# A change to a kernel

A Trainium2 kernel in raw Bass. Each change is traced through the code before it is run; then its result is given, and at the end why.

## The inputs

From the reference program:

~~~python
kernel_name = 'mk_adj_ffn_d2_adj_r2_7ddf5a'
~~~

The reference program's inputs, by name, type and shape:

~~~text
x: float32 [3327, 256]
adj: float32 [3327, 3327]
L0_gnn_weight: float32 [256, 256]
L0_gnn_bias: float32 [256]
L0_gnn_node_w: float32 [256, 1]
L0_gnn_edge_w: float32 [256, 256]
L0_ffn_Wg: float32 [256, 8]
L0_ffn_bg: float32 [8]
L0_ffn_W1: float32 [8, 256, 512]
L0_ffn_W3: float32 [8, 256, 512]
L0_ffn_W2: float32 [8, 512, 256]
L1_gnn_W: float32 [256, 256]
L1_gnn_b: float32 [256]
L1_ffn_gate_w: float32 [8, 256]
L1_ffn_w1: float32 [8, 1024, 256]
L1_ffn_b1: float32 [8, 1024]
L1_ffn_w2: float32 [8, 256, 1024]
L1_ffn_b2: float32 [8, 256]
~~~

## The kernel

This version passes the check below. Parts that the changes do not touch are left out, as marked.

~~~python
import concourse.bass as bass
from concourse import mybir
from contextlib import ExitStack
F32 = mybir.dt.float32
F32R = mybir.dt.float32r
F16 = mybir.dt.float16
BF16 = mybir.dt.bfloat16
I32 = mybir.dt.int32
ALU = mybir.AluOpType
ACT = mybir.ActivationFunctionType
AX = mybir.AxisListType.X
RMAX = bass.bass_isa.ReduceOp.max
RADD = bass.bass_isa.ReduceOp.add
P = 128
N = 3327
T = (N + P - 1) // P
# ... lines 17 to 19 left out
D = 256
KD = D // P
EPS = 1e-5
BIG = 2.0 ** 100
CH = 512
CHUNKS = [(c, min(CH, NP - c)) for c in range(0, NP, CH)]
NC = len(CHUNKS)
GROUPS = [(g, min(4, T - g)) for g in range(0, T, 4)]
NG = len(GROUPS)
GROUP = 2
NT = T // GROUP
assert NT * GROUP == T and GROUP * D == CH
E = 8
H0 = 512
H1 = 1024
# ... lines 35 to 45 stand in the diff
        step(t, t // 2, t % 2, False, t == count - 1)
def each(eng, lo, hi, step):
    turns = (hi - lo) // 3
    if turns > 1:
        with eng.Fori(0, turns) as i:
            for j in range(3):
                step(i * 3 + (lo + j))
    else:
        turns = 0
    for t in range(lo + 3 * turns, hi):
        step(t)
def known(t):
    return isinstance(t, int)
class Chain:
    def __init__(self, eng, sem):
        self.eng, self.sem, self.n = eng, sem, 0
# ... lines 62 to 66 left out
    def __init__(self, nc, ctx, name):
        self.nc, self.ctx, self.name, self.sems = nc, ctx, name, []
        ctx.callback(self.end)
    def sb(self, name, shape, dt=F32):
        return self.ctx.enter_context(self.nc.sbuf_tensor(f"{self.name}_{name}", shape, dt))
    def sem(self, name):
        self.sems.append(self.nc.alloc_semaphore(f"{self.name}_{name}"))
        return self.sems[-1]
    def end(self):
        self.nc.clear_and_free_semaphores(self.sems)
        self.nc.all_engine_barrier()
# ... lines 78 to 82 left out
    base = (T - 1) * P
# ... lines 84 to 88 left out
    for lo, hi, (sem, n) in ((0, mid, arrived[0]), (mid, T - 1, arrived[1]), (T - 1, T, arrived[2])):
        dve.wait_ge(sem, n)
        each(dve, lo, hi, lambda t: dve.bn_stats(ST[:, t, :], X[:, t, :]).then_inc(link.sem, 1))
    link.n = start + T
    dve.wait_ge(link.sem, link.n)
def row_statistics(dve, link, ST, MV, var_ready, std_ready):
    me, qe, mo, qo = (ST[:, :, k] for k in (1, 2, 4, 5))
    mean, rstd, var, tmp = (MV[:, k, :] for k in range(4))
# ... lines 97 to 104 left out
    link(dve.reciprocal(rstd, tmp))
    link(dve.tensor_tensor(tmp, rstd, rstd, ALU.mult))
    link(dve.tensor_tensor(tmp, tmp, var, ALU.mult))
    link(dve.tensor_scalar(tmp, tmp, -0.5, 1.5, ALU.mult, ALU.add))
    link(dve.tensor_tensor(rstd, rstd, tmp, ALU.mult))
# ... lines 110 to 115 stand in the diff
        X = s.sb("x", [P, T, D])
        MV = s.sb("mean_var", [P, 4, T])
        XS = s.sb("normed", [P, 2, D])
        XT = s.sb("normed_t", [P, 2, KD, P])
        EW = s.sb("edge_w", [P, KD, D])
        WN = s.sb("weight_node", [P, KD, D + 1])
        ID = s.sb("identity", [P, P])
# ... lines 123 to 125 left out
        HT, SUP, NATT = a["HT"], a["SUP"], a["NATT"]
# ... lines 127 to 132 left out
        consts = s.sem("constants_ready")
        var_ready, std_ready = s.sem("variance_ready"), s.sem("std_ready")
        normed, transposed, xt_ready = s.sem("normed"), s.sem("transposed"), s.sem("xt_ready")
# ... lines 136 to 138 left out
        with nc.Block() as block:
# ... lines 140 to 167 left out
                def norm(t, slot, first):
                    if not first:
                        dve.wait_ge(transposed, t - 1)
                    dve.tensor_scalar(XS[:, slot, :], X[:, t, :], MV[:, 0, bass.ds(t, 1)], MV[:, 1, bass.ds(t, 1)],
                                      ALU.subtract, ALU.mult).then_inc(normed, 1)
                def step(t, uses, slot, first, last):
                    if not known(t) or t + 2 < T:
                        norm(t + 2, slot, False)
                    dve.wait_ge(hi_ready, t * 2 + 1)
                    dve.tensor_copy(NL[:, bass.ds(t, 1)], bank[2 + slot][:, D:D + 1])
                    dve.tensor_tensor(SUP[:, t, 1, :], bank[2 + slot][:, 0:D], SUP[:, t, 0, :].bitcast(F32), ALU.subtract).then_inc(lo_ready, 1)
                    dve.wait_ge(hi_ready, t * 2 + 2)
                    dve.tensor_tensor(HT[:, 1, :, bass.ds(t * P, P)],
                                      bank[4 + slot][:, 0:D].rearrange("p (k n) -> p k n", k=KD),
                                      HT[:, 0, :, bass.ds(t * P, P)].bitcast(F32), ALU.subtract).then_inc(lo_ready, 1)
# ... lines 183 to 202 left out
                def copy_t(t, slot, first):
                    act.wait_ge(transposed, t + 1)
                    if not first:
                        act.wait_ge(projected, t - 1)
                    act.copy(XT[:, slot, :, :], bank[slot][:, 0:D].rearrange("p (k n) -> p k n", k=KD)).then_inc(xt_ready, 1)
                def step(t, uses, slot, first, last):
                    if not last:
                        copy_t(t + 1, 1 - slot, first and slot == 0)
                    act.wait_ge(projected, t + 1)
                    act.copy(SUP[:, t, 0, :], bank[2 + slot][:, 0:D]).then_inc(hi_ready, 1)
                    act.copy(HT[:, 0, :, bass.ds(t * P, P)],
                             bank[4 + slot][:, 0:D].rearrange("p (k n) -> p k n", k=KD)).then_inc(hi_ready, 1)
# ... lines 215 to 219 left out
            def _(pe):
                def flip(t, slot, first):
                    pe.wait_ge(normed, t + 1)
                    if not first:
                        pe.wait_ge(xt_ready, t - 1)
                    for k in range(KD):
                        last = pe.transpose(bank[slot][:, k * P:(k + 1) * P], XS[:, slot, k * P:(k + 1) * P], ID[:])
                    last.then_inc(transposed, 1)
                def step(t, uses, slot, first, last):
# ... lines 229 to 237 left out
                    for f in range(KD):
                        for k in range(KD):
                            ins = pe.matmul(bank[4 + slot][:, f * P:(f + 1) * P], EW[:, k, f * P:(f + 1) * P],
                                            XT[:, slot, k, :], start=k == 0, stop=k == KD - 1)
                    ins.then_inc(projected, 1)
                pe.wait_ge(consts, 2)
                flip(0, 0, True)
# ... lines 245 to 251 stand in the diff
        ADJ = a["ADJ"]
        NEG = s.sb("mask", [P, 2, NP], BF16)
        SC = s.sb("scores", [P, 2, NP])
        HS = s.sb("h_tile", [P, 2, 2, KD, P], F32R)
        PT = s.sb("probs_t", [P, 2, 2, CH], F32R)
        ID = s.sb("identity", [P, P])
        XB = s.sb("x", [P, 2, D])
        XO = s.sb("x_out", [P, 2, D])
        BB = s.sb("bias", [P, D])
        MX = s.sb("max", [P, 2, NC])
        TAKER = s.sb("wait_taker", [P, 2, NC])
        SM = s.sb("small", [P, 2, 6])
        consts = s.sem("constants_ready")
# ... lines 265 to 267 left out
        x_in = [s.sem(f"x_loaded{i}") for i in range(2)]
# ... lines 269 to 272 left out
        max_ready, out_part, out_ready = s.sem("max_ready"), s.sem("out_part"), s.sem("out_ready")
        flipped, hi_ready, lo_ready = s.sem("probs_transposed"), s.sem("probs_hi"), s.sem("probs_lo")
# ... lines 275 to 281 stand in the diff
        def half(slot, g):
            return (slot + g) % 2
        with nc.Block() as block:
            @block.sync
            def _(sp):
                sp.wait_ge(edge, 1)
                sp.dma_start(BB[:], a["bias"].partition_broadcast(P)).then_inc(bias_in, 16)
                def store(t, slot):
                    sp.wait_ge(out_ready, t + 1)
                    sp.dma_start(rows(a["x1"], t), XO[:, slot, :]).then_inc(x_out[slot], 16)
                def step(t, uses, slot, first, last):
                    if not first:
                        sp.wait_ge(mask_ready, t - 1)
                    base = (T - 1) * P
                    tail = ((0, TAIL_A), (TAIL_A, TAIL))
                    if last:
                        for lo, hi in tail:
                            sp.dma_start(ADJ[lo:hi, slot, 0:N], a["adj"][base + lo:base + hi, :]).then_inc(adj_in[slot], 16)
                    elif not first:
# ... lines 301 to 314 stand in the diff
            def _(pool):
                pool.memset(ID[:], 0.0).then_inc(consts, 1)
                pool.wait_ge(consts, 1)
                pool.affine_select(out=ID[:], in_=ID[:], compare_op=ALU.not_equal, fill=1.0, base=0,
                                   pattern=[[-1, P]], channel_multiplier=1).then_inc(consts, 1)
                pool.memset(ADJ[:, :, N:NP], 0.0).then_inc(edge, 1)
                def step(t, uses, slot, first, last):
                    if not first:
                        pool.wait_ge(adj_in[slot], uses * 16 + (16 if last else 0))
                        pool.wait_ge(masked, (t - 1) * NC)
                        pool.wait_ge(mask_out[slot], uses * 16)
                    pool.tensor_copy(HS[:, slot, :, :, :].rearrange("p a k n -> p (a k) n"),
# ... lines 327 to 335 stand in the diff
                    act.wait_ge(neg_max, t + 1)
                    act.activation(SC[:, slot, :], SC[:, slot, :], ACT.Exp, bias=SM[:, slot, 0:1],
                                   accum_out=SM[:, slot, 1:2]).then_inc(exp_done, 1)
                    for g, (g0, gn) in enumerate(GROUPS):
                        act.wait_ge(flipped, t * NG + g + 1)
# ... lines 341 to 347 left out
            def _(dve):
                def rest(t, slot, groups):
                    for g in groups:
                        g0, gn = GROUPS[g]
                        dve.wait_ge(hi_ready, t * NG + g + 1)
                        dve.tensor_tensor(PT[:, half(slot, g), 1, 0:gn * P], bank[4 + half(slot, g)][:, 0:gn * P],
                                          PT[:, half(slot, g), 0, 0:gn * P].bitcast(F32), ALU.subtract).then_inc(lo_ready, 1)
                def score(t, slot, first, midway=None):
# ... lines 356 to 371 left out
                    dve.tensor_scalar(SM[:, slot, 0:1], SM[:, slot, 2:3], -1.0, None, ALU.mult).then_inc(neg_max, 1)
                def step(t, uses, slot, first, last):
                    if last:
# ... lines 375 to 381 stand in the diff
                    dve.scalar_tensor_tensor(SM[:, slot, 5:6], SM[:, slot, 4:5], SM[:, slot, 3:4],
                                             NATT[:, bass.ds(t, 1)], ALU.mult, ALU.mult).then_inc(factor, 1)
# ... lines 384 to 390 stand in the diff
                    dve.wait_ge(x_ready, t + 1)
                    dve.scalar_tensor_tensor(XO[:, slot, :], bank[6 + slot][:, D:2 * D], SM[:, slot, 5:6],
                                             XO[:, slot, :], ALU.mult, ALU.add).then_inc(out_part, 1)
                    dve.wait_ge(out_part, t + 1)
# ... lines 395 to 404 stand in the diff
                    pe.wait_ge(h_ready, t + 1)
                    for c, (c0, cn) in enumerate(CHUNKS):
# ... lines 407 to 413 left out
                        for n, (hs, hm) in enumerate(parts):
                            for k in range(KD):
                                ins = pe.matmul(bank[c % 4][:, 0:cn], HS[:, slot, hs, k, :], HT[:, hm, k, c0:c0 + cn],
                                                start=n == 0 and k == 0, stop=n == 2 and k == KD - 1)
                        ins.then_inc(qk_done, 1)
                def flip(t, slot, g, first):
                    g0, gn = GROUPS[g]
                    if not (first and slot == 0 and g < 2):
                        pe.wait_ge(lo_ready, t * NG + g - 1)
                    for j in range(gn):
                        ins = pe.transpose(bank[4 + half(slot, g)][:, j * P:(j + 1) * P],
                                           SC[:, slot, (g0 + j) * P:(g0 + j + 1) * P], ID[:])
                    ins.then_inc(flipped, 1)
# ... lines 427 to 456 left out
def combine(nc, a, bank, x_in, gates, x_out, parts):
    with ExitStack() as ctx:
        s = Stage(nc, ctx, "comb1" if parts is not None else "comb2")
        X = s.sb("x", [P, T, D])
        Y = s.sb("y", [P, 2, T, D])
        edges = [0, 3, 9, 15, 21, 24, T]
        spans = list(zip(edges[:-1], edges[1:]))
        y_loaded = [[s.sem(f"y{k}_loaded{i}") for i in range(len(spans))] for k in range(2)]
        x_loaded = [s.sem(f"x_loaded{i}") for i in range(len(spans))]
        gated = [s.sem(f"y{k}_gated") for k in range(2)]
# ... lines 467 to 469 left out
        var_ready, std_ready = s.sem("variance_ready"), s.sem("std_ready")
        normed, hi_ready = s.sem("normed"), s.sem("hi_ready")
        if parts is not None:
            MV = s.sb("mean_var", [P, 4, T])
        def by_tile(dram):
            return dram.rearrange("(t p) d -> p t d", p=P)
        with nc.Block() as block:
# ... lines 477 to 513 left out
                def rest(n):
                    lo, hi = spans[n]
                    dve.wait_ge(hi_ready, n + 1)
                    dve.tensor_tensor(parts[:, lo:hi, 1, :], Y[:, 0, lo:hi, :], parts[:, lo:hi, 0, :], ALU.subtract)
# ... lines 518 to 525 left out
            def _(act):
                for n, (lo, hi) in enumerate(spans):
                    for k in range(2):
                        act.wait_ge(y_loaded[k][n], 16)
                        each(act, lo, hi, lambda t: act.mul(Y[:, k, t, :], Y[:, k, t, :], gates[:, k, bass.ds(t, 1)]).then_inc(gated[k], 1))
                if parts is None:
                    return
                square_root(act, MV, var_ready, std_ready)
# ... lines 534 to 554 stand in the diff
        SCAN = [s.sb(f"scan{i}", [P, E, T]) for i in range(3)]
        EX = [s.sb(f"per_expert{i}", [P, E]) for i in range(4)]
        SL, SI, QI = s.sb("slot", [P, 2, T]), s.sb("slot_int", [P, 2, T], I32), s.sb("place_int", [P, 2, T], I32)
        SF, QF = s.sb("slot_tile", [P, 2, T], BF16), s.sb("slot_place", [P, 2, T], BF16)
        OQ, OS = s.sb("hot_place", [P, 2, 2, GROUP, P], BF16), s.sb("hot_tile", [P, 2, 2, GROUP, S], BF16)
# ... lines 560 to 604 stand in the diff
                                   pattern=[[-P, T]], channel_multiplier=-1).then_inc(consts, 1)
                small = dict(allow_small_or_imprecise_dtypes=True)
                pool.iota(IE[:], [[1, E]], base=0, channel_multiplier=0, **small).then_inc(consts, 1)
                pool.iota(IK[:], [[P, T]], base=0, channel_multiplier=0, **small).then_inc(consts, 1)
                pool.iota(IQ[:], [[1, P]], base=0, channel_multiplier=0, **small).then_inc(consts, 1)
                pool.iota(IS[:], [[1, S]], base=0, channel_multiplier=0, **small).then_inc(consts, 1)
                pool.iota(ROW[:], [[P, S]], base=PAIR_ROWS + 1, channel_multiplier=1, **small).then_inc(consts, 1)
                pool.iota(TILE[:], [[T, 2], [1, T]], base=0, channel_multiplier=0, **small).then_inc(consts, 1)
# ... lines 613 to 638 stand in the diff
                pe.matmul(bank[7][:, 0:T * E], ONES[:], used, start=True, stop=True).then_inc(counted, 1)
                def invert(t, uses, slot, first, last):
                    pe.wait_ge(hot_ready, t + 1)
                    for n in range(2 * GROUP):
                        k, j = divmod(n, GROUP)
                        ins = pe.matmul(bank[0][:, 0:2 * S], OQ[:, slot, k, j, :], OV[:, slot, k, j, :, :].rearrange("p v s -> p (v s)"),
                                        start=first and slot == 0 and n == 0, stop=last and n == 2 * GROUP - 1)
                    ins.then_inc(hot_used, 1)
# ... lines 647 to 680 stand in the diff
                    return v.unsqueeze(1).to_broadcast([P, T, E])
                A, B, C = (w[:] for w in W3D)
                m = [TOP[:, 0, :], TOP[:, 1, :]]
                rest = LG[:]
# ... lines 685 to 699 left out
                link(dve.tensor_tensor(r["gates"][:, 1, :], r["gates"][:, 0, :], TOP[:, 3, :], ALU.mult))
# ... lines 701 to 767 left out
                link(dve.tensor_scalar(v1, v0, NP + 0.5, -float(NP), ALU.is_gt, ALU.mult))
                link(dve.scalar_tensor_tensor(v2, v0, -1.0, v1, ALU.add, ALU.add))
                link(dve.tensor_scalar(v1, v2, 0.0, None, ALU.max))
                link(dve.tensor_copy(r["tok"][:], v1))
class Weights:
# ... lines 773 to 786 stand in the diff
            sp.dma_start(self.BO[:], self.b_out.partition_broadcast(P)).then_inc(self.b_loaded, 16)
def experts(nc, a, bank, name, w, H, r):
    gated = w.b_in is None
    KH = H // P
    HB = H // CH
    WIN = 2 * H if gated else H
    assert WIN == 2 * CH
    WI, WO = w.WI, w.WO
    with ExitStack() as ctx:
        s = Stage(nc, ctx, name)
        ID = s.sb("identity", [P, P])
        XG = s.sb("x_gathered", [P, 2, D])
        TAKER = s.sb("wait_taker", [P, 2, 2])
        ZERO = s.sb("zero", [NP - N, D])
        XT = s.sb("x_t", [P, 2, 2, KD, P], F32R)
# ... lines 802 to 805 left out
        DVE_TAKER = s.sb("dve_wait_taker", [P, 1])
# ... lines 807 to 809 left out
        consts = s.sem("identity_ready")
# ... lines 811 to 813 left out
        x_flipped, xt_hi, xt_ready = s.sem("x_transposed"), s.sem("xt_hi"), s.sem("xt_ready")
# ... lines 815 to 829 left out
        with nc.Block() as block:
# ... lines 831 to 861 left out
                def step(t, uses, slot, first, last):
                    if nxt := ahead(t, uses, slot, 2):
                        gather(*nxt)
                    if before := ahead(t, uses, slot, -1):
                        scatter(*before)
                    if last:
                        scatter(t, uses, slot)
# ... lines 869 to 917 left out
                def step(t, uses, slot, first, last):
                    flip_hidden(t, uses, slot)
                    if nxt := ahead(t, uses, slot, 1):
                        first_layer(*nxt)
                    if nxt := ahead(t, uses, slot, 2):
                        flip_x(*nxt)
                    second_layer(t, uses, slot)
# ... lines 925 to 958 left out
                def step(t, uses, slot, first, last):
                    hidden_out(t, uses, slot)
                    nxt = ahead(t, uses, slot, 1)
                    if gated and nxt:
                        silu(*nxt)
                    if nxt := ahead(t, uses, slot, 2):
                        copy_x(*nxt)
# ... lines 966 to 973 left out
            def _(dve):
# ... lines 975 to 1053 left out
                if not gated:
                    dve.wait_ge(w.b_loaded, 32)
                hidden(0, 0, 0)
                load_expert(1, 0)
# ... lines 1058 to 1064 stand in the diff
    with ExitStack() as ctx:
        s = Stage(nc, ctx, "nbr")
        NEG = s.sb("mask", [P, 2, NP], BF16)
        ID, IDF = s.sb("identity", [P, P], BF16), s.sb("identity_f32", [P, P])
        AT = s.sb("adj_t", [P, 2, 8 * P], F16)
        WT = s.sb("w_t", [P, KD, D])
        BB = s.sb("bias", [P, D])
        XB, XO = s.sb("x", [P, 2, D]), s.sb("x_out", [P, 2, D])
        AGH, AG = s.sb("sum_hi", [P, 2, D]), s.sb("sum", [P, 2, D])
        AGT = s.sb("sum_t", [P, 2, KD, P])
        PRE = s.sb("before_relu", [P, 2, D])
        consts, w_loaded = s.sem("identity_ready"), s.sem("w_loaded")
        mask_in = [s.sem(f"mask_loaded{i}") for i in range(2)]
        x_loaded = [s.sem(f"x_loaded{i}") for i in range(2)]
        x_stored = [s.sem(f"x_stored{i}") for i in range(2)]
        flipped, at_ready, used = s.sem("mask_transposed"), s.sem("adj_t_ready"), s.sem("group_multiplied")
# ... lines 1081 to 1087 stand in the diff
            def _(sp):
                def store(t, slot):
                    sp.wait_ge(x_ready, t + 1)
                    sp.dma_start(a["x3"][bass.ds(t * P, P), :], XO[:, slot, :]).then_inc(x_stored[slot], 16)
                def step(t, uses, slot, first, last):
# ... lines 1093 to 1104 stand in the diff
            def _(pool):
                for n, i in enumerate((ID, IDF)):
                    pool.memset(i[:], 0.0).then_inc(consts, 1)
# ... lines 1108 to 1113 stand in the diff
                    g0, gn = GS[g]
                    if g == 0:
                        pe.wait_ge(mask_in[slot], (uses + 1) * 16)
                    if not (first and slot == 0 and g < 2):
                        pe.wait_ge(at_ready if g % 2 == 0 else at_odd, t * (G // 2) + g // 2)
                    for j in range(gn):
                        ins = pe.transpose(bf[g % 2][:, j * P:(j + 1) * P], NEG[:, slot, (g0 + j) * P:(g0 + j + 1) * P], ID[:])
                    ins.then_inc(flipped, 1)
# ... lines 1122 to 1158 left out
                flip(0, 0, 0, 0, True)
                pe.wait_ge(w_loaded, 32)
                tiles(pe, T, step)
            @block.scalar
# ... lines 1163 to 1168 stand in the diff
                        act.wait_ge(used, t * G + g - 1)
                    w = GS[g][1] * P
# ... lines 1171 to 1193 left out
            def _(dve):
# ... lines 1195 to 1200 left out
                def add(t, slot, first):
# ... lines 1202 to 1204 left out
                    dve.tensor_tensor(AG[:, slot, :], bank[2 + slot][:, D:2 * D], AGH[:, slot, :], ALU.add).then_inc(ag_ready, 1)
                def finish(t, uses, slot, first):
                    dve.wait_ge(out_done, t + 1)
                    dve.tensor_tensor(PRE[:, slot, :], bank[6 + slot][:, 0:D], BB[:], ALU.add).then_inc(pre_ready, 1)
# ... lines 1209 to 1231 stand in the diff
        def dram(name, shape, dt=F32):
            return nc.dram_tensor(name, shape, dt, kind="Internal").ap()
        def routing(name, keep):
            t = lambda what, shape, dt: keep.enter_context(nc.sbuf_tensor(f"{name}_{what}", shape, dt))
            return dict(gates=t("gates", [P, 2, T], F32), tok=t("tok", [P, S], I32), dst=t("dst", [P, S], I32),
                        expert=t("expert", [P, S], I32))
        a = dict(x=x, adj=adj, weight=weight, bias=bias, node_w=node_w, edge_w=edge_w, w_t=w_t, b=b)
        a["mask"] = dram("mask", [T, P, NP], BF16)
        for name in ("x1", "x2", "x3", "xn"):
# ... lines 1241 to 1269 stand in the diff
        e, n, m = w.shape
        return np.ascontiguousarray(w.reshape(e, n // P, P, m).transpose(2, 1, 0, 3).reshape(P, n // P, e * m))
    w13 = np.concatenate([i["L0_ffn_W1"], i["L0_ffn_W3"]], axis=2)
    return dict(
        x=i["x"], adj=i["adj"], weight=i["L0_gnn_weight"], bias=i["L0_gnn_bias"], node_w=i["L0_gnn_node_w"],
        edge_w=i["L0_gnn_edge_w"], wg=blocks(i["L0_ffn_Wg"][None]), bg=i["L0_ffn_bg"], w13=blocks(w13),
        w2=blocks(i["L0_ffn_W2"]), w_t=blocks(i["L1_gnn_W"].T[None]), b=i["L1_gnn_b"],
        gate_t=blocks(i["L1_ffn_gate_w"].T[None]), w1_t=blocks(i["L1_ffn_w1"].transpose(0, 2, 1)),
        b1=i["L1_ffn_b1"].reshape(E * H1 // P, P).T, w2_t=blocks(i["L1_ffn_w2"].transpose(0, 2, 1)), b2=i["L1_ffn_b2"].reshape(-1))
# ... lines 1279 to 1284 left out
    for name, value in layout({k: np.asarray(v) for k, v in inputs.items()}).items():
        value = np.ascontiguousarray(value)
# ... lines 1287 to 1292 left out
~~~

## The check

Each version is built for the chip and then run in the instruction-level simulator with its race detector on. The run must end, and the outputs must be finite and agree with the reference within bounds. A version can fail by a data race, a semaphore race, a deadlock, NaN or inf, wrong values, a read of memory that it has not written, or a refusal by the build. The simulator fills memory that was never written with NaN and refuses most reads of bytes that still belong to an earlier tile.

## Change 1, to the kernel above

~~~diff
--- before.py
+++ after.py
@@ -35,11 +35,11 @@
 PAIRS = 2 * N
 S = (PAIRS - E) // P + E
 PAIR_ROWS = 2 * NP
-def tiles(eng, count, step):
+def tiles(eng, count, step, head=2):
     turns = (count - 2) // 2
-    step(0, 0, 0, True, False)
-    step(1, 0, 1, True, False)
-    with eng.Fori(1, turns) as i:
+    for t in range(head):
+        step(t, t // 2, t % 2, t < 2, False)
+    with eng.Fori(head // 2, turns) as i:
         step(i * 2, i, 0, False, False)
         step(i * 2 + 1, i, 1, False, False)
     for t in range(2 * turns, count):
@@ -110,6 +110,82 @@
 def square_root(act, MV, var_ready, std_ready):
     act.wait_ge(var_ready, 1)
     act.activation(MV[:, 3, :], MV[:, 2, :], ACT.Sqrt).then_inc(std_ready, 1)
+class Gate:
+    LN_STEPS = 8
+    PIECES = 4
+    def __init__(self, s, XO, gate_w, gate_b, LG, xn):
+        self.XO, self.gate_w, self.gate_b, self.LG, self.xn = XO, gate_w, gate_b, LG, xn
+        self.GW, self.GB = s.sb("gate_w", [P, E, D]), s.sb("gate_b", [P, E])
+        self.PR = s.sb("gate_products", [P, E, D])
+        self.XN = s.sb("x_normed", [P, 2, D])
+        self.ROW, self.MV = s.sb("row_sums", [P, 2, 6]), s.sb("mean_var", [P, 2, 2])
+        self.RS, self.POWER = s.sb("rstd", [P, 2, 4]), s.sb("minus_half", [P, 1])
+        self.LS = s.sb("logit_sums", [P, 2, E])
+        self.w_loaded, self.w_ready = s.sem("gate_w_loaded"), s.sem("gate_w_ready")
+        self.sums_ready, self.stats_ready = s.sem("row_sums_ready"), s.sem("row_stats_ready")
+        self.ln_step, self.normed = s.sem("norm_step"), s.sem("normed")
+        self.product_ready, self.reduced = s.sem("products_ready"), s.sem("products_reduced")
+        self.logits_ready = s.sem("logits_ready")
+        self.xn_stored = [s.sem(f"normed_stored{i}") for i in range(2)]
+    def load(self, act):
+        flat = self.gate_w.rearrange("p k e -> (p k e)")
+        act.dma_start(self.PR[:].rearrange("p e d -> p (e d)"), flat.partition_broadcast(P)).then_inc(self.w_loaded, 16)
+        if self.gate_b is not None:
+            act.dma_start(self.GB[:], self.gate_b.partition_broadcast(P)).then_inc(self.w_loaded, 16)
+    def prepare(self, pool):
+        pool.memset(self.POWER[:], -0.5).then_inc(self.w_ready, 1)
+        if self.gate_b is None:
+            pool.memset(self.GB[:], 0.0).then_inc(self.w_ready, 1)
+        pool.wait_ge(self.w_loaded, 16 if self.gate_b is None else 32)
+        raw = self.PR[:].rearrange("p e d -> p (e d)").rearrange("p (q k e) -> p e k q", k=KD, e=E)
+        for k in range(KD):
+            pool.tensor_copy(self.GW[:, :, k * P:(k + 1) * P], raw[:, :, k, :]).then_inc(self.w_ready, 1)
+        pool.wait_ge(self.w_ready, KD + 1 + (self.gate_b is None))
+    def stats(self, dve, t, slot):
+        dve.bn_stats(self.ROW[:, slot, :], self.XO[:, slot, :]).then_inc(self.sums_ready, 1)
+        dve.wait_ge(self.sums_ready, t + 1)
+        if not known(t) or t >= 2:
+            dve.wait_ge(self.normed, t - 1)
+        dve.bn_aggr(self.MV[:, slot, :], self.ROW[:, slot, :]).then_inc(self.stats_ready, 1)
+    def norm(self, pool, t, uses, slot):
+        def link(ins):
+            ins.then_inc(self.ln_step, 1)
+            link.n += 1
+            pool.wait_ge(self.ln_step, t * (self.LN_STEPS - 1) + link.n)
+        link.n = 0
+        mean, var = self.MV[:, slot, 0:1], self.MV[:, slot, 1:2]
+        v, minus, r, tmp = (self.RS[:, slot, k:k + 1] for k in range(4))
+        pool.wait_ge(self.stats_ready, t + 1)
+        link(pool.tensor_scalar(v, var, EPS, 1.0, ALU.add, ALU.mult))
+        link(pool.tensor_scalar(minus, mean, -1.0, 0.0, ALU.mult, ALU.add))
+        link(pool.tensor_tensor(r, v, self.POWER[:], ALU.pow))
+        link(pool.tensor_tensor(tmp, r, r, ALU.mult))
+        link(pool.tensor_tensor(tmp, tmp, v, ALU.mult))
+        link(pool.tensor_scalar(tmp, tmp, -0.5, 1.5, ALU.mult, ALU.add))
+        link(pool.tensor_tensor(r, r, tmp, ALU.mult))
+        if not known(t) or t >= 2:
+            pool.wait_ge(self.xn_stored[slot], uses * 16)
+        pool.tensor_scalar(self.XN[:, slot, :], self.XO[:, slot, :], minus, r, ALU.add, ALU.mult).then_inc(self.normed, 1)
+        pool.wait_ge(self.normed, t + 1)
+        if not known(t) or t >= 1:
+            pool.wait_ge(self.reduced, t * self.PIECES)
+        pool.tensor_tensor(self.PR[:], self.XN[:, slot, :].unsqueeze(1).to_broadcast([P, E, D]), self.GW[:],
+                           ALU.mult).then_inc(self.product_ready, 1)
+    def store(self, sp, t, slot):
+        sp.wait_ge(self.normed, t + 1)
+        sp.dma_start(self.xn[bass.ds(t * P, P), :], self.XN[:, slot, :]).then_inc(self.xn_stored[slot], 16)
+    def reduce(self, dve, t, slot, piece):
+        n = E // self.PIECES
+        dve.wait_ge(self.product_ready, t + 1)
+        dve.tensor_reduce(out=self.LS[:, slot, piece * n:(piece + 1) * n], in_=self.PR[:, piece * n:(piece + 1) * n, :],
+                          axis=AX, op=ALU.add).then_inc(self.reduced, 1)
+    def logits(self, dve, t, slot):
+        dve.wait_ge(self.w_ready, KD + 1 + (self.gate_b is None))
+        dve.wait_ge(self.reduced, (t + 1) * self.PIECES)
+        dve.tensor_tensor(self.LG[:, t, :], self.LS[:, slot, :], self.GB[:], ALU.add).then_inc(self.logits_ready, 1)
+    def end(self, sp):
+        for slot in range(2):
+            sp.wait_ge(self.xn_stored[slot], T // 2 * 16)
 def project(nc, a, bank):
     with ExitStack() as ctx:
         s = Stage(nc, ctx, "proj")
@@ -245,7 +321,7 @@
                 pe.wait_ge(edge_in, 16)
                 pe.wait_ge(node_in, 32)
                 tiles(pe, T, step)
-def attend(nc, a, bank):
+def attend(nc, a, bank, gate_w, gate_b, LG):
     HT, SUP, NATT = a["HT"], a["SUP"], a["NATT"]
     with ExitStack() as ctx:
         s = Stage(nc, ctx, "attn")
@@ -275,7 +351,7 @@
         pv_group = s.sem("group_multiplied")
         factor, x_ready = s.sem("factor_ready"), s.sem("x_out_ready")
         x_out = [s.sem(f"x_stored{i}") for i in range(2)]
-        sums_ready = s.sem("sums_ready")
+        gate = Gate(s, XO, gate_w, gate_b, LG, a["xn"])
         def rows(dram, t):
             return dram[bass.ds(t * P, P), :]
         EARLY = 2
@@ -301,14 +377,17 @@
                         sp.dma_start(ADJ[:, slot, 0:N], rows(a["adj"], t)).then_inc(adj_in[slot], 16)
                     if not first:
                         store(t - 2, slot)
+                        gate.store(sp, t - 2, slot)
                     if last:
                         for lo, hi in tail:
                             sp.dma_start(XB[lo:hi, slot, :], a["x"][base + lo:base + hi, :]).then_inc(x_in[slot], 16)
                     else:
                         sp.dma_start(XB[:, slot, :], rows(a["x"], t)).then_inc(x_in[slot], 16)
                 tiles(sp, T, step)
-                store(T - 2, T % 2)
-                store(T - 1, (T - 1) % 2)
+                for t in (T - 2, T - 1):
+                    store(t, t % 2)
+                    gate.store(sp, t, t % 2)
+                gate.end(sp)
                 for slot in range(2):
                     sp.wait_ge(x_out[slot], T // 2 * 16)
             @block.gpsimd
@@ -326,10 +405,16 @@
                     pool.tensor_copy(HS[:, slot, :, :, :].rearrange("p a k n -> p (a k) n"),
                                      HT[:, :, :, bass.ds(t * P, P)].rearrange("p a k n -> p (a k) n").bitcast(F32)).then_inc(h_ready, 1)
                     pool.tensor_scalar(NEG[:, slot, :], ADJ[:, slot, :], BIG, -BIG, ALU.mult, ALU.add).then_inc(mask_ready, 1)
+                    if not known(t) or t >= 3:
+                        gate.norm(pool, t - 3, uses - 2 + slot, 1 - slot)
                 pool.wait_ge(edge, 1)
-                tiles(pool, T, step)
+                gate.prepare(pool)
+                tiles(pool, T, step, head=6)
+                for t in range(T - 3, T):
+                    gate.norm(pool, t, t // 2, t % 2)
             @block.scalar
             def _(act):
+                gate.load(act)
                 def step(t, uses, slot, first, last):
                     act.wait_ge(mask_ready, t + 1)
                     act.dma_start(a["mask"][t, :, :], NEG[:, slot, :]).then_inc(mask_out[slot], 16)
@@ -375,7 +460,12 @@
                         rest(t, slot, range(EARLY))
                     else:
                         score(t + 1, 1 - slot, first and slot == 0, lambda: rest(t, slot, range(EARLY)))
-                    rest(t, slot, range(EARLY, NG))
+                    for g in range(EARLY, NG):
+                        rest(t, slot, [g])
+                        if g - EARLY < Gate.PIECES and not (first and slot == 0):
+                            gate.reduce(dve, t - 1, 1 - slot, g - EARLY)
+                    if not (first and slot == 0):
+                        gate.logits(dve, t - 1, 1 - slot)
                     dve.wait_ge(exp_done, t + 1)
                     dve.reciprocal(SM[:, slot, 4:5], SM[:, slot, 1:2]).then_inc(factor, 1)
                     dve.wait_ge(factor, t * 2 + 1)
@@ -384,7 +474,7 @@
                     dve.wait_ge(x_in[slot], (uses + 1) * 16 + (16 if last else 0))
                     if not first:
                         dve.wait_ge(x_out[slot], uses * 16)
-                        dve.wait_ge(sums_ready, t - 1)
+                        dve.wait_ge(gate.normed, t - 1)
                     dve.tensor_tensor(XO[:, slot, :], XB[:, slot, :], BB[:], ALU.add).then_inc(x_ready, 1)
                     dve.wait_ge(factor, t * 2 + 2)
                     dve.wait_ge(pv_group, (t + 1) * NG)
@@ -395,10 +485,13 @@
                     dve.scalar_tensor_tensor(XO[:, slot, :], bank[6 + slot][:, 0:D], SM[:, slot, 5:6],
                                              XO[:, slot, :], ALU.mult, ALU.add).then_inc(out_ready, 1)
                     dve.wait_ge(out_ready, t + 1)
-                    dve.bn_stats(a["ST"][:, t, :], XO[:, slot, :]).then_inc(sums_ready, 1)
+                    gate.stats(dve, t, slot)
                 dve.wait_ge(bias_in, 16)
                 score(0, 0, True)
                 tiles(dve, T, step)
+                for piece in range(Gate.PIECES):
+                    gate.reduce(dve, T - 1, (T - 1) % 2, piece)
+                gate.logits(dve, T - 1, (T - 1) % 2)
             @block.tensor
             def _(pe):
                 def scores(t, slot, first, midway=None):
@@ -534,21 +627,15 @@
                 for lo, hi in spans:
                     act.wait_ge(normed, hi)
                     act.copy(parts[:, lo:hi, 0, :], Y[:, 0, lo:hi, :]).then_inc(hi_ready, 1)
-def route(nc, a, bank, name, x_in, gate_w, gate_b, r, w, X):
+def route(nc, bank, name, LG, r, w, load):
     with ExitStack() as ctx:
         s = Stage(nc, ctx, name)
-        MV = s.sb("mean_var", [P, 4, T])
-        XT = s.sb("normed_t", [P, 2, GROUP, KD, P])
-        GW = s.sb("gate_w", [P, KD, E])
-        GB = s.sb("gate_b", [P, E])
-        ID = s.sb("identity", [P, P])
         ONES = s.sb("ones", [P, P], BF16)
         BEFORE, USED = s.sb("before", [P, P], BF16), s.sb("pair_count", [P, T, E], BF16)
         VAL = s.sb("valid", [P, T])
         IE, IK, IQ = s.sb("iota_expert", [P, E]), s.sb("iota_tile", [P, T]), s.sb("iota_place", [P, P], BF16)
         IS, ROW = s.sb("iota_slot_tile", [P, S], BF16), s.sb("empty_row", [P, S])
         TILE, LOW = s.sb("pair_tile", [P, 2, T], BF16), s.sb("pair_low", [P, 1])
-        LG = s.sb("logits", [P, T, E])
         W3D = [s.sb(f"work{i}", [P, T, E]) for i in range(3)]
         OH = [s.sb(f"one_hot{i}", [P, T, E]) for i in range(2)]
         TOP = s.sb("top", [P, 4, T])
@@ -560,45 +647,22 @@
         OV = s.sb("hot_value", [P, 2, 2, GROUP, 2, S], BF16)
         EC = s.sb("expert_cmp", [P, S, E])
         V = [s.sb(f"value{i}", [P, S]) for i in range(3)]
-        edges = [0, 6, 12, 18, T]
-        spans = list(zip(edges[:-1], edges[1:]))
-        x_loaded = [s.sem(f"x_loaded{i}") for i in range(len(spans))]
-        gate_in = s.sem("gate_loaded")
         consts, c0 = s.sem("constants_ready"), s.sem("constants_begun")
         chain = s.sem("dve_chain")
-        var_ready, std_ready = s.sem("variance_ready"), s.sem("std_ready")
-        normed, transposed, xt_ready = s.sem("normed"), s.sem("transposed"), s.sem("xt_ready")
-        gated, logit_ready = s.sem("gated"), s.sem("logit_ready")
-        xn_stored = s.sem("normed_stored")
         diff_ready, exp_ready = s.sem("difference_ready"), s.sem("gate_exp_ready")
         used_ready, counted = s.sem("pairs_ready"), s.sem("pairs_counted")
         tile_hot, hot_ready, hot_used = s.sem("tile_one_hot"), s.sem("one_hots_ready"), s.sem("one_hots_used")
-        BLOCKS = [(j, k) for j in range(GROUP) for k in range(KD)]
-        NCONST = 12 if gate_b is None else 11
+        NCONST = 10
         with nc.Block() as block:
             @block.sync
             def _(sp):
-                view = x_in.rearrange("(t p) d -> p t d", p=P)
-                for sem, (lo, hi) in zip(x_loaded, spans):
-                    sp.dma_start(X[:, lo:hi, :], view[:, lo:hi, :]).then_inc(sem, 16)
-                sp.wait_ge(x_loaded[-1], 16)
-                w.load(sp)
-                out = a["xn"].rearrange("(t p) d -> p t d", p=P)
-                for lo, hi in spans:
-                    sp.wait_ge(normed, hi)
-                    sp.dma_start(out[:, lo:hi, :], X[:, lo:hi, :]).then_inc(xn_stored, 16)
-                sp.wait_ge(xn_stored, len(spans) * 16)
+                load(sp)
             @block.gpsimd
             def _(pool):
-                pool.memset(ID[:], 0.0).then_inc(c0, 1)
                 pool.memset(BEFORE[:], 1.0).then_inc(c0, 1)
                 pool.memset(VAL[:], 1.0).then_inc(c0, 1)
-                if gate_b is None:
-                    pool.memset(GB[:], 0.0).then_inc(consts, 1)
                 pool.memset(ONES[:], 1.0).then_inc(consts, 1)
-                pool.wait_ge(c0, 3)
-                pool.affine_select(out=ID[:], in_=ID[:], compare_op=ALU.not_equal, fill=1.0, base=0,
-                                   pattern=[[-1, P]], channel_multiplier=1).then_inc(consts, 1)
+                pool.wait_ge(c0, 2)
                 pool.affine_select(out=BEFORE[:], in_=BEFORE[:], compare_op=ALU.is_gt, fill=0.0, base=0,
                                    pattern=[[1, P]], channel_multiplier=-1).then_inc(consts, 1)
                 pool.affine_select(out=VAL[:], in_=VAL[:], compare_op=ALU.is_gt, fill=0.0, base=N,
@@ -613,26 +677,7 @@
                 pool.iota(LOW[:], [[0, 1]], base=1, channel_multiplier=1, **small).then_inc(consts, 1)
             @block.tensor
             def _(pe):
-                def flip(g):
-                    pe.wait_ge(normed, (g + 1) * GROUP)
-                    if g >= 2:
-                        pe.wait_ge(xt_ready, g - 1)
-                    for n, (j, k) in enumerate(BLOCKS):
-                        last = pe.transpose(bank[g % 2][:, n * P:(n + 1) * P],
-                                            X[:, g * GROUP + j, k * P:(k + 1) * P], ID[:])
-                    last.then_inc(transposed, 1)
                 pe.wait_ge(consts, NCONST)
-                flip(0)
-                pe.wait_ge(gate_in, 16 if gate_b is None else 32)
-                for g in range(NT):
-                    if g + 1 < NT:
-                        flip(g + 1)
-                    pe.wait_ge(xt_ready, g + 1)
-                    for n, (j, k) in enumerate(BLOCKS):
-                        tile = g * GROUP + j
-                        ins = pe.matmul(bank[2][:, tile * E:(tile + 1) * E], XT[:, g % 2, j, k, :], GW[:, k, :],
-                                        start=k == 0, stop=k == KD - 1)
-                    ins.then_inc(gated, 1)
                 pe.wait_ge(used_ready, 1)
                 used = USED[:].rearrange("p t e -> p (t e)")
                 pe.matmul(bank[6][:, 0:T * E], BEFORE[:], used, start=True, stop=True)
@@ -647,34 +692,12 @@
                 tiles(pe, NT, invert)
             @block.scalar
             def _(act):
-                act.dma_start(GW[:], gate_w).then_inc(gate_in, 16)
-                if gate_b is not None:
-                    act.dma_start(GB[:], gate_b.partition_broadcast(P)).then_inc(gate_in, 16)
-                square_root(act, MV, var_ready, std_ready)
-                def copy_t(t, uses, slot, first, last):
-                    act.wait_ge(transposed, t + 1)
-                    if not first:
-                        act.wait_ge(gated, t - 1)
-                    act.copy(XT[:, slot, :, :, :].rearrange("p j k n -> p (j k n)"), bank[slot][:, :]).then_inc(xt_ready, 1)
-                tiles(act, NT, copy_t)
                 act.wait_ge(diff_ready, 1)
                 act.activation(TOP[:, 3, :], TOP[:, 2, :], ACT.Exp).then_inc(exp_ready, 1)
             @block.vector
             def _(dve):
                 link = Chain(dve, chain)
-                row_statistics(dve, link, a["ST"], MV, var_ready, std_ready)
                 dve.wait_ge(consts, NCONST)
-                dve.wait_ge(gate_in, 16 if gate_b is None else 32)
-                def norm(t):
-                    dve.tensor_scalar(X[:, t, :], X[:, t, :], MV[:, 0, bass.ds(t, 1)], MV[:, 1, bass.ds(t, 1)],
-                                      ALU.subtract, ALU.mult).then_inc(normed, 1)
-                for sem, (lo, hi) in zip(x_loaded, spans):
-                    dve.wait_ge(sem, 16)
-                    each(dve, lo, hi, norm)
-                dve.wait_ge(gated, NT)
-                dve.tensor_tensor(LG[:], bank[2][:, 0:T * E].rearrange("p (t e) -> p t e", e=E),
-                                  GB[:].unsqueeze(1).to_broadcast([P, T, E]), ALU.add).then_inc(logit_ready, 1)
-                dve.wait_ge(logit_ready, 1)
                 def per_tile(v):
                     return v.unsqueeze(2).to_broadcast([P, T, E])
                 def per_expert(v):
@@ -773,14 +796,24 @@
     def __init__(self, nc, keep, name, w_in, w_out, b_in=None, b_out=None):
         s = Stage(nc, keep, name)
         self.w_in, self.w_out, self.b_in, self.b_out = w_in, w_out, b_in, b_out
-        self.WI, self.WO = s.sb("w_in", [P, KD, w_in.shape[2]]), s.sb("w_out", list(w_out.shape))
+        self.s = s
+        self.WI = s.sb("w_in", [P, KD, w_in.shape[2]])
         self.in_loaded, self.out_loaded = s.sem("w_in_loaded"), s.sem("w_out_loaded")
         if b_in is not None:
-            self.BI, self.BO = s.sb("b_in", list(b_in.shape)), s.sb("b_out", [P, E * D])
             self.b_loaded = s.sem("b_loaded")
+    def place_out(self, keep):
+        nc, name = self.s.nc, self.s.name
+        self.WO = keep.enter_context(nc.sbuf_tensor(f"{name}_w_out", list(self.w_out.shape), F32))
+        if self.b_in is not None:
+            self.BI = keep.enter_context(nc.sbuf_tensor(f"{name}_b_in", list(self.b_in.shape), F32))
+            self.BO = keep.enter_context(nc.sbuf_tensor(f"{name}_b_out", [P, E * D], F32))
     def load(self, sp):
+        self.load_in(sp)
+        self.load_out(sp)
+    def load_in(self, sp):
         for k in range(KD):
             sp.dma_start(self.WI[:, k, :], self.w_in[:, k, :]).then_inc(self.in_loaded, 16)
+    def load_out(self, sp):
         sp.dma_start(self.WO[:], self.w_out).then_inc(self.out_loaded, 16)
         if self.b_in is not None:
             sp.dma_start(self.BI[:], self.b_in).then_inc(self.b_loaded, 16)
@@ -1058,7 +1091,7 @@
                 load_expert(2, 1)
                 split_w_in(1, 2)
                 tiles(dve, S, step)
-def neighbours(nc, a, bank, XH):
+def neighbours(nc, a, bank, XH, gate_w, LG, w):
     GS = [(g, min(8, T - g)) for g in range(0, T, 8)]
     G = len(GS)
     assert G % 2 == 0
@@ -1081,7 +1114,7 @@
         at_odd = s.sem("adj_t_odd_ready")
         hi_ready, ag_ready, ag_flipped, agt_ready = s.sem("sum_hi_ready"), s.sem("sum_ready"), s.sem("sum_transposed"), s.sem("sum_t_ready")
         out_done, pre_ready, x_ready = s.sem("product_ready"), s.sem("pre_ready"), s.sem("x_ready")
-        sums_ready = s.sem("sums_ready")
+        gate = Gate(s, XO, gate_w, None, LG, a["xn"])
         bf = [bank[i][:, :].bitcast(BF16) for i in range(2)]
         with nc.Block() as block:
             @block.sync
@@ -1093,12 +1126,19 @@
                     if not first:
                         sp.wait_ge(flipped, (t - 1) * G)
                     sp.dma_start(NEG[:, slot, :], a["mask"][t, :, :]).then_inc(mask_in[slot], 16)
+                    if not known(t) or t >= 3:
+                        gate.store(sp, t - 3, 1 - slot)
                     if not first:
                         store(t - 2, slot)
                     sp.dma_start(XB[:, slot, :], a["x2"][bass.ds(t * P, P), :]).then_inc(x_loaded[slot], 16)
-                tiles(sp, T, step)
-                store(T - 2, 0)
-                store(T - 1, 1)
+                    if known(t) and t == 3:
+                        w.load_in(sp)
+                tiles(sp, T, step, head=4)
+                gate.store(sp, T - 3, (T - 3) % 2)
+                for t in (T - 2, T - 1):
+                    store(t, t % 2)
+                    gate.store(sp, t, t % 2)
+                gate.end(sp)
                 for slot in range(2):
                     sp.wait_ge(x_stored[slot], T // 2 * 16)
             @block.gpsimd
@@ -1108,6 +1148,8 @@
                     pool.wait_ge(consts, 2 * n + 1)
                     pool.affine_select(out=i[:], in_=i[:], compare_op=ALU.not_equal, fill=1.0, base=0,
                                        pattern=[[-1, P]], channel_multiplier=1).then_inc(consts, 1)
+                gate.prepare(pool)
+                tiles(pool, T, lambda t, uses, slot, first, last: gate.norm(pool, t, uses, slot))
             @block.tensor
             def _(pe):
                 def flip(t, uses, slot, g, first):
@@ -1163,6 +1205,7 @@
             def _(act):
                 act.dma_start(WT[:], a["w_t"]).then_inc(w_loaded, 16)
                 act.dma_start(BB[:], a["b"].partition_broadcast(P)).then_inc(w_loaded, 16)
+                gate.load(act)
                 def even(t, slot, g, first):
                     act.wait_ge(flipped, t * G + g + 1)
                     if not (first and slot == 0 and g < 2):
@@ -1209,23 +1252,34 @@
                     dve.wait_ge(x_loaded[slot], (uses + 1) * 16)
                     if not first:
                         dve.wait_ge(x_stored[slot], uses * 16)
-                        dve.wait_ge(sums_ready, t - 1)
+                        dve.wait_ge(gate.normed, t - 1)
                     dve.wait_ge(pre_ready, t + 1)
                     dve.scalar_tensor_tensor(XO[:, slot, :], PRE[:, slot, :], 0.0, XB[:, slot, :], ALU.max, ALU.add).then_inc(x_ready, 1)
                     dve.wait_ge(x_ready, t + 1)
-                    dve.bn_stats(a["ST"][:, t, :], XO[:, slot, :]).then_inc(sums_ready, 1)
+                    gate.stats(dve, t, slot)
                 def step(t, uses, slot, first, last):
                     very_first = first and slot == 0
                     if not very_first:
                         add(t - 1, 1 - slot, first)
                     odd(t, slot, 1, first)
+                    if not first:
+                        for piece in range(Gate.PIECES // 2):
+                            gate.reduce(dve, t - 2, slot, piece)
                     odd(t, slot, 3, first)
+                    if not first:
+                        for piece in range(Gate.PIECES // 2, Gate.PIECES):
+                            gate.reduce(dve, t - 2, slot, piece)
+                        gate.logits(dve, t - 2, slot)
                     if not very_first:
                         finish(t - 1, uses - (1 - slot), 1 - slot, first)
                     if last:
                         add(t, slot, False)
                         finish(t, uses, slot, False)
                 tiles(dve, T, step)
+                for t in (T - 2, T - 1):
+                    for piece in range(Gate.PIECES):
+                        gate.reduce(dve, t, t % 2, piece)
+                    gate.logits(dve, t, t % 2)
 def build(nc, x, adj, weight, bias, node_w, edge_w, wg, bg, w13, w2, w_t, b, gate_t, w1_t, b1, w2_t, b2, out, stop=99):
     with ExitStack() as ctx:
         bank = [ctx.enter_context(nc.psum_tensor(f"bank{i}", [P, CH], F32)) for i in range(8)]
@@ -1241,29 +1295,30 @@
             a[name] = dram(name, [NP, D])
         a["y"] = dram("y", [PAIR_ROWS + S * P, D])
         a["ST"] = ctx.enter_context(nc.sbuf_tensor("row_sums", [P, T, 6], F32))
+        r = routing("route", ctx)
+        LG = ctx.enter_context(nc.sbuf_tensor("logits", [P, T, E], F32))
         with ExitStack() as keep:
             a["ADJ"] = keep.enter_context(nc.sbuf_tensor("adj_tile", [P, 2, NP], F32))
             a["HT"] = keep.enter_context(nc.sbuf_tensor("h_t", [P, 2, KD, NP], F32R))
             a["SUP"] = keep.enter_context(nc.sbuf_tensor("support", [P, T, 2, D], F32R))
             a["NATT"] = keep.enter_context(nc.sbuf_tensor("node_attention", [P, T], F32))
             project(nc, a, bank)
-            attend(nc, a, bank)
-        for layer, (x_in, gate, gate_b, weights, H) in enumerate((
-                (a["x1"], wg, bg, (w13, w2), H0), (a["x3"], gate_t, None, (w1_t, w2_t, b1, b2), H1))):
+            attend(nc, a, bank, wg, bg, LG)
+        with ExitStack() as while_used:
+            w = Weights(nc, while_used, "w0", w13, w2)
+            w.place_out(while_used)
+            route(nc, bank, "gate0", LG, r, w, w.load)
+            experts(nc, a, bank, "ffn0", w, H0, r)
+        with ExitStack() as while_used:
+            w = Weights(nc, while_used, "w1", w1_t, w2_t, b1, b2)
             with ExitStack() as keep:
-                r = routing(f"route{layer}", keep)
-                with ExitStack() as while_used:
-                    w = Weights(nc, while_used, f"w{layer}", *weights)
-                    with ExitStack() as normed:
-                        X = normed.enter_context(nc.sbuf_tensor(f"x_normed{layer}", [P, T, D], F32))
-                        route(nc, a, bank, f"gate{layer}", x_in, gate, gate_b, r, w, X)
-                    experts(nc, a, bank, f"ffn{layer}", w, H, r)
-                if layer == 0:
-                    XH = keep.enter_context(nc.sbuf_tensor("normed_parts", [P, T, 2, D], F16))
-                    combine(nc, a, bank, x_in, r["gates"], a["x2"], XH)
-                    neighbours(nc, a, bank, XH)
-                else:
-                    combine(nc, a, bank, x_in, r["gates"], out, None)
+                XH = keep.enter_context(nc.sbuf_tensor("normed_parts", [P, T, 2, D], F16))
+                combine(nc, a, bank, a["x1"], r["gates"], a["x2"], XH)
+                neighbours(nc, a, bank, XH, gate_t, LG, w)
+            w.place_out(while_used)
+            route(nc, bank, "gate1", LG, r, w, w.load_out)
+            experts(nc, a, bank, "ffn1", w, H1, r)
+        combine(nc, a, bank, a["x3"], r["gates"], out, None)
 def layout(i):
     import numpy as np
     def blocks(w):
~~~

### Trace

1. Hunks in order.
 - `tiles` gains `head`; `Fori` starts at `head // 2` and still ends at `turns`.
 - A new class `Gate` has 10 SBUF tensors and 11 semaphores.
 - `attend` builds a Gate. SP adds `gate.store`, pool adds `gate.norm` (head=6), ACT adds `gate.load`, and DVE adds `reduce`, `logits` and `stats`.
 - `route` loses the norm and logit parts, with NCONST 10.
 - `Weights` is split into `load_in`, `load_out` and `place_out`.
 - `neighbours` builds a Gate with bias None; SP uses head=4.
 - `build` keeps one `r` and one `LG`, and reorders lifetimes.

2. Constants. T = ceil(3327/128) = 26, NP = 3328, NG = 7, NT = 13, S = (6654-8)//128+8 = 59. For count 26, turns = 12: heads 0,1, the loop covers i=1..11 (t=2..23), the tail 24,25. With head=6 the loop is i=3..11, t=6..23. With head=4 it is i=2..11, t=4..23. For NT = 13, turns = 5: heads 0,1, loop 2..9, tail 10..12. Coverage is whole for each.

3. `first` under head: `t < 2`, so t=2..5 pass first=False with integer t. In the attention pool step `uses*16` at t=2 is 16, as in the loop. `t - 3` at t=3, slot 1, uses 1: `uses - 2 + slot` = 0, slot 0; tile 0 has uses 0. t=4, slot 0, uses 2: 0, slot 1; tile 1 has uses 0. t=25, slot 1, uses 12: 11, slot 0; tile 22 has uses 11. The indices agree.

4. Norm chain. LN_STEPS = 8 but the links number seven: v, minus, pow, r*r, tmp*v, tmp affine, r*tmp. The wait is `t * 7 + link.n`, so the factor 7 matches seven increments. Each pool op waits for its predecessor; the Trainium skill's GPSIMD page says consecutive Pool instructions are not a barrier between cores. Here partitions stay within a core anyway.

5. XN, RS and PR reuse. XN[slot] for tile t waits `xn_stored[slot] >= uses*16`: tile 2 needs 16, i.e. the store of tile 0. The product read of XN by tile t-2 is an older Pool instruction. Is it ordered against this write? Tile t-1 waited `reduced >= (t-1)*4`, which is after product t-2. PR at tile t waits `reduced >= t*4`, all four reductions of tile t-1. RS is overwritten two tiles later, after `wait normed`. This closes.

6. MV on DVE: `bn_aggr` for t waits `normed >= t-1`, so tile t-2 was normed. ROW: `bn_stats` t writes ROW[slot], last read by `bn_aggr` t-2. Is that complete before the write? `stats_ready >= t-1` was needed by norm t-2, and `normed >= t-1` is waited by DVE before XO reuse at tile t in both stages. It closes.

7. XO readers. In attention, `XO` at t waits `x_out[slot] >= uses*16` and `gate.normed >= t-1`; the pool reads XO for t-2 and increments `normed` on that instruction. `bn_stats` t-2 precedes, through `stats_ready`. Closed. In `neighbours` the same pair stands in `finish`.

8. Attention cycle check. DVE step t reduces tile t-1, needing `product_ready >= t`. Pool does norm(t-1) in its step t+2, after `mask_ready` for t+2. Pool step t+2 needs: adj for t+2; `masked >= (t+1)*NC`, all masked chunks of tiles up to t; `mask_out[slot]` for tile t, ACT's store; and the HS write of slot t+2. The printed pool lines hold no wait for HS beyond left-out ones, but scores t must have read it: the matmuls of scores(t) are complete once `masked` for tile t is. DVE has scored t+1 before these reductions begin (`score(t + 1, ...)` is first). So `masked` holds. SP for adj t+2 waits `mask_ready >= t+1`, tile t's mask, done at pool step t.

9. SP order in that cycle: SP step s issues the ADJ load, then `store(s-2)`, then `gate.store(s-2)`, waiting `normed >= s-1`, then XB s. Adj t+2 is issued in SP step t+2, behind step t+1, which contains `gate.store(t-1)`: `normed >= t`, i.e. norm(t-1). Norm(t-1) is run by pool step t+2, which waits adj_in for tile t+2. Is this circular? The lines around the ADJ load are partly left out: `elif not first:` precedes line 301 and `sp.dma_start(ADJ[:, slot, 0:N], rows(a["adj"], t))` is under it. Take t=2: SP step 3 loads adj 3, then `store(1)`, `gate.store(1)` needs normed 2, norm(1). Pool does norm(1) at step 4, needing adj 4 in `adj_in[0]`. Adj 4 is issued in SP step 4, after step 3's `gate.store(1)`. Pool step 4 waits `adj_in[0] >= uses*16` = 32 with uses = 2.

10. What does the wait count denote? Tile 4 is the third use of slot 0. The wait is `uses * 16` = 32, not 48, under `if not first`. For slot 0, the loads would be tiles 0, 2, 4. If tile 0 loaded through this semaphore, 32 would mean tiles 0 and 2 only, stale data for tile 4. With last (t=25, uses 12) the wait is 12*16+16 = 208, and the last load is two DMAs of 16. Slot 1 tiles 1,3,..,25: if tile 1 does not count, tiles 3..23 give 11*16 = 176 plus 32 = 208. So the count fits loads of tiles 2 onward only, the first two loaded elsewhere; consistent with the `elif not first`. Hence 32 means tiles 2 and 4: the wait is truly on tile 4's load.

11. So does SP run a tile ahead? The branch `rows(a["adj"], t)` loads tile t in step t, and its wait `mask_ready >= t - 1` is mask t-2. Nothing printed loads t+1. So adj 4 is issued first thing in SP step 4. Order on SP's queue: step 3 `gate.store(1)` before step 4's adj 4. `gate.store` waits `normed >= 2`; norm(1) runs at pool step 4 (`t - 3` = 1), after `adj_in[0] >= 32`. But SP step 3 uses `t - 2` = 1. Therefore SP waits for norm(1), pool waits for adj 4, and adj 4 is behind that SP wait. Even earlier: SP step 2, `gate.store(0)` needs `normed >= 1`; norm(0) runs in pool step 3, after `adj_in[1] >= 16` for tile 3 (uses 1), issued in SP step 3, behind.

12. Could step 3's adj_in count be met otherwise? Left-out lines 301 neighbours (inside the `tail` branch region) are printed: lines 300-301 run from `elif not first` to the load with only unprinted nothing between, as the hunk starts at 301 right after. Tiles 0 and 1 are loaded in lines outside this function, possibly in project, on another semaphore (`ADJ` is made before `project`). Were tile 1 counted on `adj_in[1]`, 16 would pass early and pool would read tile 3's slot before its load, and the final count of 208 would fall short of the last load's 224. The passing code's totals rule that reading out. Nothing on ACT or DVE loads adj in printed lines.

13. Does project's line 84 hint matter? `base = (T - 1) * P` with left-out lines belongs to the X load, not ADJ. SP's hold is therefore a true cycle: SP step 2 → normed 1 → pool step 3 → adj 3 → SP step 3.

14. Remaining places. In `neighbours`, SP stores t-3 before `store(t-2)`; pool norm runs t with no pipeline delay, and DVE reduces t-2 after. Norm(t-3) needs `reduced >= (t-3)*4`, tile t-4, reduced in DVE step t-2, which needs masks only through t-2; no cycle. `consts` in route: BEFORE, VAL, ONES, seven iotas give 10. `ALU.pow` and [P,1] pointers on pool: the Trainium skill does not say otherwise. `end`: 13*16 = 208 per slot matches 13 stores.

15. Weighing: the attention cycle holds on every schedule, at the third SP step, before any routing code runs. The forecast is a hang.

Verdict before the run: it deadlocks (chance of passing: 6 in 100).

### Result

The version deadlocked.

~~~text
DeadlockException: Deadlock detected!
simulate(): machine quiescent with 48 timeline(s) still parked — deadlock:
  core 0 I-1075: parked on SemWait { wait: SyncWait { sync_type: semaphore, id: 118, ant_name: Some("attn_probs_transposed"), wait_mode: sem_ge_imm, wait_value: Some(13), wait_reg: None }, receive_overhead_ns: 4 }
  core 0 I-1361: parked on SemWait { wait: SyncWait { sync_type: semaphore, id: 132, ant_name: Some("attn_products_ready"), wait_mode: sem_ge_imm, wait_value: Some(1), wait_reg: None }, receive_overhead_ns: 7 }
  core 0 I-2063: parked on SemWait { wait: SyncWait { sync_type: semaphore, id: 120, ant_name: Some("attn_probs_lo"), wait_mode: sem_ge_imm, wait_value: Some(11), wait_reg: None }, receive_overhead_ns: 29 }
[cut]
~~~

## Trying a fix

Steps 11 and 13 found it. `attn_products_ready` 1 is DVE's reduction of tile 0; `attn_probs_transposed` 13 and `attn_probs_lo` 11 lie behind it. The printed message is cut. SP must store tile t - 3 after issuing adjacency t, as `neighbours` already does after its mask load.

~~~diff
--- before.py
+++ after.py
@@ -378,5 +378,6 @@
                     if not first:
                         store(t - 2, slot)
-                        gate.store(sp, t - 2, slot)
+                    if not known(t) or t >= 3:
+                        gate.store(sp, t - 3, 1 - slot)
                     if last:
                         for lo, hi in tail:
@@ -384,5 +385,6 @@
                     else:
                         sp.dma_start(XB[:, slot, :], rows(a["x"], t)).then_inc(x_in[slot], 16)
-                tiles(sp, T, step)
+                tiles(sp, T, step, head=4)
+                gate.store(sp, T - 3, (T - 3) % 2)
                 for t in (T - 2, T - 1):
                     store(t, t % 2)
~~~

Adjacency t is now queued before the waits for norm(t - 3), and the earlier SP step waits only for norm(t - 4), so the cycle opens. `head=4` keeps tile -1 out of the loop, and the added store of tile 23 keeps 13 stores per slot. Norm(t - 3) needs only the store of tile t - 5. Routing and the second layer have not run yet and may hide a race or a value fault. Chance of passing: 82 in 100.

The patched version passed the check.

The run confirms that the moved store opens the cycle and that no second fault showed in the check; the patched version was not run on a chip. This cures the fault. It gives up one SP step: the store of each normed row, which frees its slot of `XN`, now stands one step further on in SP's order.

"SP must store tile t - 3" is too strong: running `gate.norm` before Pool's `adj_in` wait would also open the cycle by the code, though this was not run. "Waits only for norm(t - 4)" leaves out SP's waits on `mask_ready` and `out_ready`. "Needs only the store of tile t - 5" leaves out `stats_ready` and `reduced`.

## Why change 1 failed

The rule is in the code order. SP and Pool each go through their waits in order, so an adjacency load must not stand behind a wait for work that Pool does only after that load arrives.

Before the change SP's printed waits in step t were `mask_ready` and, through `store(t - 2, slot)`, `out_ready`. Neither needs Pool beyond its step t - 1.

A chip would hang too: the waits can never be met, and the Trainium skill's hang page lists unsatisfiable semaphore waits as a cause.

The trace in hindsight. The cycle found in steps 9, 11 and 13 is the real one, and the run of the patched version agrees; step 11 decided it.

Step 1 is false in "10 SBUF tensors": the constructor makes nine (GW, GB, PR, XN, ROW, MV, RS, POWER, LS).

Step 9 is false in saying that the lines around the ADJ load are partly left out: `elif not first:` stands in the listing and the load under it in the diff. Steps 10 and 12 drew from the printed wait counts that tiles 0 and 1 are not counted on `adj_in`; where those tiles are loaded is left out, so "possibly in project" was a guess. Step 8 gave DVE's wait in general form, `product_ready >= t`, but the trace did not say that DVE would stop on it at t = 1, which the message shows. It named no second fault, and the patched version showed none.

To carry over. When a store that waits for a result is put on an in-order queue that also issues loads, check whether the producer of that result must first wait, directly or through other engines, for a load issued behind the store.
